# A change to a kernel

A Trainium2 kernel in raw Bass. Each change is traced through the code before it is run; then its result is given, and at the end why.

## The inputs

From the reference program:

~~~python
kernel_name = 'mk_vit_tower_cls_d2_tok_img1024_r4_85823e'
~~~

The reference program's inputs, by name, type and shape:

~~~text
x: float32 [8, 256, 64, 2]
cls_tok: float32 [1, 1, 256]
L0_tok_log_dt: float32 [256]
L0_tok_inv_A_real: float32 [256, 64]
L0_tok_A_imag: float32 [256, 64]
L0_tok_B_ri: float32 [256, 64, 2]
L0_attn_W_qkv: float32 [256, 768]
L0_attn_b_qkv: float32 [768]
L0_attn_W_proj: float32 [256, 256]
L0_attn_b_proj: float32 [256]
L0_ffn_Wr: float32 [256, 8]
L0_ffn_W1: float32 [8, 256, 384]
L0_ffn_W2: float32 [8, 384, 256]
L0_ffn_W3: float32 [8, 256, 384]
L1_attn_in_proj_w: float32 [768, 256]
L1_attn_in_proj_b: float32 [768]
L1_attn_out_proj_w: float32 [256, 256]
L1_attn_out_proj_b: float32 [256]
L1_attn_Qp_w: float32 [64, 256]
L1_attn_Qp_b: float32 [64]
L1_attn_Kp_w: float32 [64, 256]
L1_attn_Kp_b: float32 [64]
L1_attn_Vp_w: float32 [256, 256]
L1_attn_Vp_b: float32 [256]
L1_attn_lam: float32 []
L1_attn_ff1_w: float32 [1024, 256]
L1_attn_ff1_b: float32 [1024]
L1_attn_ff2_w: float32 [256, 1024]
L1_attn_ff2_b: float32 [256]
L1_attn_ln1_g: float32 [256]
L1_attn_ln1_b: float32 [256]
L1_attn_ln2_g: float32 [256]
L1_attn_ln2_b: float32 [256]
L1_ffn_w_gate: float32 [704, 256]
L1_ffn_w_up: float32 [704, 256]
L1_ffn_w_down: float32 [256, 704]
~~~

## The kernel

This version passes the check below. Parts that the changes do not touch are left out, as marked.

~~~python
import math
from contextlib import ExitStack
import concourse.bass as bass
from concourse import mybir
ALU = mybir.AluOpType
ACT = mybir.ActivationFunctionType
AX = mybir.AxisListType
F32 = mybir.dt.float32
I32 = mybir.dt.int32
U32 = mybir.dt.uint32
ds = bass.ds
P = 128
# ... lines 13 to 16 left out
TOK = HID + 1
KC = SEQ // P
# ... lines 19 to 24 left out
        self.base, self.before, self.n = 0, 0, 0
    def begin(self):
        self.before, self.n = self.base + self.n, 0
# ... lines 28 to 78 left out
def tokenizer(nc, mem, io, loads, sem, sb, pb):
# ... lines 80 to 103 left out
    ps = pb("tk_ps", [P, 8, 512])
# ... lines 105 to 108 left out
    (loaded, x_in, vst, pst, chain, g_re, g_im, g_sb, g_ps, w16, powers16, powers_v, powers_p, powers_a, u_re, u_im,
     u_act, q_block, k_ps, k_sb, t_ps, t_sb, begun, cls_in, fetched, eye, emptied) = (sem("tk_" + n) for n in (
# ... lines 111 to 122 left out
    with nc.Block() as block:
        @block.sync
        def _(sp):
# ... lines 126 to 135 left out
            for dst, src in loads:
                sp.dma_start(dst, src).then_inc(fetched, 16)
# ... lines 138 to 146 left out
        def _(act):
# ... lines 148 to 158 left out
            def take(k, p):
                act.wait_ge(k_ps, k + 1)
# ... lines 161 to 179 left out
        def _(pool):
# ... lines 181 to 239 left out
            def block_im(k, p, first):
                s.unit(k)
                if not first:
                    pool.wait_ge(k_ps, k - 1)
# ... lines 244 to 260 left out
        def _(dve):
# ... lines 262 to 334 left out
            def block_re(k, p, first):
                s.unit(k)
                if not first:
                    dve.wait_ge(k_ps, k - 1)
# ... lines 339 to 359 left out
        def _(pe):
            def products(k, p, first):
# ... lines 362 to 379 left out
                last.then_inc(k_ps, 1)
# ... lines 381 to 416 left out
        src, r, b = src[:, t, :], rstd[:, t:t + 1], nmr[:, t:t + 1]
    else:
        src, r, b = src[:, ds(t, 1), :], rstd[:, ds(t, 1)], nmr[:, ds(t, 1)]
    return nc.scalar.activation(out, src, ACT.Identity, bias=b, scale=r)
# ... lines 421 to 423 left out
        src, m, r = h[:, t, :], mv[:, t, 0:1], rstd[:, t:t + 1]
    else:
        src, m, r = h[:, ds(t, 1), :], mv[:, ds(t, 1), 0], rstd[:, ds(t, 1)]
# ... lines 427 to 445 left out
def banded_attention(nc, mem, w, d, loads, sem, sb, pb):
# ... lines 447 to 451 left out
    xT = sb("ba_xT", [P, 2, KC, TOK])
# ... lines 453 to 457 left out
    S = sb("ba_s", [P, 2, 2, TOK])
# ... lines 459 to 464 left out
    on = sb("ba_on", [P, 2, SEQ])
# ... lines 466 to 473 left out
    ps = pb("ba_ps", [P, 8, 512])
    XB, QB, KB, VB, CB, YB = 0, 1, 3, 5, 6, 7
# ... lines 476 to 482 left out
    with nc.Block() as block:
        @block.sync
        def _(sp):
# ... lines 486 to 490 left out
            for dst, src in loads:
                sp.dma_start(dst, src).then_inc(z["fetched"], 16)
            sp.wait_ge(z["fetched"], 16 * len(loads))
        @block.gpsimd
        def _(pool):
# ... lines 496 to 501 left out
            def front(u, p):
                if not isinstance(u, int):
                    pool.wait_ge(z["k_ps"], u - 1)
                nc.gpsimd.tensor_copy(xT[:, p, :, 0:1], xTc[:, :, ds(u, 1)]).then_inc(z["xc_ready"], 1)
# ... lines 506 to 530 left out
        def _(act):
# ... lines 532 to 534 left out
            def queries(u, p):
                act.wait_ge(z["x_ps"], u + 1)
                nc.scalar.activation(xT[:, p, :, 1:TOK], ps[:, XB, :].rearrange("p (k t) -> p k t", k=KC),
                                     ACT.Copy).then_inc(z["xt_ready"], 1)
                act.wait_ge(z["q_ps"], u + 1)
                for m in range(KC):
                    nc.scalar.activation(qT[:, p, m, :], ps[:, QB + m, 0:TOK], ACT.Identity,
                                         bias=w["bqk"][:, m:m + 1]).then_inc(z["qk_sb"], 1)
                    nc.scalar.activation(qc[:, m, ds(u, 1)], ps[:, QB + m, 0:1], ACT.Identity,
                                         bias=w["bqk"][:, m:m + 1])
            def keys(u):
                act.wait_ge(z["k_ps"], u + 1)
                for m in range(KC):
                    nc.scalar.activation(kT[:, ds(u, 1), m, :], ps[:, KB + m, 0:TOK], ACT.Identity,
                                         bias=w["bqk"][:, KC + m:KC + m + 1]).then_inc(z["qk_sb"], 1)
# ... lines 550 to 581 left out
            act.wait_ge(z["mc_ready"], 1)
# ... lines 583 to 595 left out
        def _(dve):
# ... lines 597 to 614 left out
            def values(u):
                dve.wait_ge(z["v_ps"], u + 1)
                tt(v[:, ds(u, 1), :, :] if not isinstance(u, int) else v[:, u],
                   ps[:, VB, :].rearrange("p (c d) -> p c d", c=2), bc(w["bv"][:, :], 1, 2), ALU.add
                   ).then_inc(z["v_sb"], 1)
# ... lines 620 to 678 left out
            nc.vector.tensor_reduce(nm[0:BATCH, 0, 0:1], Sc, AX.X, ALU.max, negate=True
                                    ).then_inc(z["mc_ready"], 1)
# ... lines 681 to 700 left out
        def _(pe):
# ... lines 702 to 718 left out
            def queries(u, p):
                pe.wait_ge(z["xt_ready"], u + 1)
                pe.wait_ge(z["xc_ready"], u + 1)
                if not isinstance(u, int) or u:
                    pe.wait_ge(z["s_sb"], u)
                features(u, p, 0)
                features(u, p, 1).then_inc(z["q_ps"], 1)
            def values(u, p):
                for t in range(2):
                    for k in range(KC):
                        last = nc.tensor.matmul(ps[:, VB, t * SEQ:(t + 1) * SEQ], xT[:, p, k, 1 + t * P:1 + (t + 1) * P],
                                                w["qkv"][:, k, 2 * SEQ:3 * SEQ],
                                                start=(k == 0), stop=(k == KC - 1))
                last.then_inc(z["v_ps"], 1)
# ... lines 733 to 800 left out
            def body(u, p, first, more):
# ... lines 802 to 817 left out
                features(u + 1, 1 - p, 3).then_inc(z["k_ps"], 1)
# ... lines 819 to 824 left out
            features(0, 0, 3).then_inc(z["k_ps"], 1)
# ... lines 826 to 853 left out
def high_part(eng, out, src):
    return eng.tensor_scalar(out.bitcast(I32), src.bitcast(I32), HIGH, None, ALU.bitwise_and)
def split_product(nc, out, lhs, rhs, start, stop):
    for i, (a, b) in enumerate(((0, 0), (0, 1), (1, 0))):
        last = nc.tensor.matmul(out, lhs[a], rhs[b], start=start and i == 0,
                                stop=stop and i == 2)
    return last
NE, HD = 8, 384
# ... lines 862 to 868 left out
def routed_experts(nc, mem, w, d, loads, sem, sb, pb):
# ... lines 870 to 882 left out
    before = sb("ex_before", [P, P])
# ... lines 884 to 916 left out
    xT = sb("ex_xT", [P, 2, KC, P])
    sl = sb("ex_sl", [P, 2, HD])
# ... lines 919 to 922 left out
    ps = pb("ex_ps", [P, 8, 512])
    LB, RB = 4, 3
    GROUPS = ((0, 2), (2, 4), (4, 8), (8, 12), (12, TILES))
# ... lines 926 to 936 left out
    with nc.Block() as block:
        @block.sync
        def _(sp):
            for dst, src in loads:
                sp.dma_start(dst, src).then_inc(z["fetched"], 16)
# ... lines 942 to 995 left out
        def _(act):
            cp = nc.scalar.activation
            for u in range(BATCH + 1):
# ... lines 999 to 1001 left out
                cols = BATCH if u == BATCH else 2 * P
# ... lines 1003 to 1018 left out
            for t in range(NT):
# ... lines 1020 to 1022 left out
                cp(sl[:, t % 2, :], ps[:, GB + t % 2, 0:HD], ACT.Silu).then_inc(z["sl_ready"], 1)
# ... lines 1024 to 1029 left out
        def _(dve):
# ... lines 1031 to 1041 left out
            def choose(g):
                lo, hi = GROUPS[g]
# ... lines 1044 to 1064 left out
            def place_rows(g):
                lo, hi = GROUPS[g]
# ... lines 1067 to 1210 left out
            def hidden(t):
# ... lines 1212 to 1215 left out
                tt(hid[:, t % 2, :], sl[:, t % 2, :], ps[:, UB + t % 2, 0:HD], ALU.mult).then_inc(z["hid_ready"], 1)
# ... lines 1217 to 1243 left out
        def _(pe):
            mm = nc.tensor.matmul
# ... lines 1246 to 1265 left out
            def ranks(g):
                lo, hi = GROUPS[g]
# ... lines 1268 to 1336 left out
def fused_attention(nc, mem, w, d, loads, sem, sb, pb):
    ident, zt, h = mem["ident"], mem["z"], mem["h"]
    pos_i, share, y_rows = mem["pos_i"], mem["share"], d["y_rows"]
    NH, DH, R, KEEP, FILL = 16, 16, 64, 51, 5
# ... lines 1341 to 1344 left out
    LONG = 16 * TOK
# ... lines 1346 to 1353 left out
    xT = sb("fa_xT", [P, 2, KC, TOK])
    qf = sb("fa_qf", [P, 2, KC, TOK])
    kf = sb("fa_kf", [P, KC, TOK])
    qhl = sb("fa_qhl", [P, 2, KC, TOK])
    khl = sb("fa_khl", [P, 2, KC, TOK])
    qs = sb("fa_qs", [P, 2, LONG], F32R)
    ks = sb("fa_ks", [P, 2, LONG + 1], F32R)
# ... lines 1361 to 1408 left out
    v2all = qs[:, 0, 0:BATCH * 2 * SEQ].bitcast(F32).rearrange(
        "p (b c n) -> p b c n", b=BATCH, c=2)
    ps = pb("fa_ps", [P, 8, 512])
    SB, ST, CB, FB = 0, 4, 6, 7
# ... lines 1413 to 1419 stand in the diff
             "rsb_in", "cn_ready", "cc_ready", "proj_ps", "z_added", "fetched", "s2c_in", "m2c_ready", "e2c_ready", "wkc_ready",
# ... lines 1421 to 1432 stand in the diff
        body(0, 0, True, True, True, True)
        with eng.Fori(0, 2) as i:
# ... lines 1435 to 1438 left out
    def slots(strips):
        return strips[:, :, 0:LONG].rearrange("r p (h n) -> r p h n", h=NH)
    def head(j, lo, n):
        return slice(j * TOK + lo, j * TOK + lo + n)
    def group(g):
        return slice(8 * g, 8 * g + 8)
    with nc.Block() as block:
        @block.sync
        def _(sp):
# ... lines 1448 to 1453 left out
            def sparse_class_values(u, p):
                if not isinstance(u, int) or u:
                    sp.wait_ge(z["v2c_in"], 16 * u)
                if not isinstance(u, int) or u >= 2:
                    sp.wait_ge(z["proj_ps"], u - 1)
# ... lines 1459 to 1485 stand in the diff
                    sp.wait_ge(z["st_ps"], N * (u - 1))
                sp.dma_start(slots(qs)[TOPS:P, p, group(g), 1:TOK].bitcast(F32), mT[:, g, :]).then_inc(z["m_in"], 16)
# ... lines 1488 to 1491 left out
            def values_out(u, p):
                sp.wait_ge(z["v2_taken"], 2 * u + 2)
                dst = d["fa_v2"][u] if isinstance(u, int) else d["fa_v2"][ds(u, 1)].rearrange("o p c n -> (o p) c n")
                sp.dma_start(dst, v2[:, p]).then_inc(z["v2_out"], 16)
            def sums_out(u, p):
# ... lines 1497 to 1499 left out
                sp.dma_start(d["fa_sum"].rearrange("j (c n) -> j c n", c=QUADS), cx[DH:P:STRIP, p, :, :]).then_inc(z["sm_out"], 16)
# ... lines 1501 to 1521 left out
            def all_values():
                sp.wait_ge(z["v2_out"], 16 * BATCH)
                sp.wait_ge(z["st_ps"], N * (BATCH - 1))
# ... lines 1525 to 1538 stand in the diff
                else:
                    all_class_scores()
# ... lines 1541 to 1546 left out
                shares_in(u)
                if more:
# ... lines 1549 to 1560 stand in the diff
            class_values(0, 0)
            sparse_class_values(0, 0)
# ... lines 1563 to 1569 left out
        def _(pool):
# ... lines 1571 to 1606 left out
            step(g.tensor_scalar(w["bqk"][:, 0:KC], w["bqk"][:, 0:KC], 0.25, None, ALU.mult))
# ... lines 1608 to 1611 left out
            reciprocal_deviation(nc, pool, mem, s, (slice(CLS, TILES),))
            shift(nc, pool, mem, s, (slice(CLS, TILES),))
# ... lines 1614 to 1624 left out
                                 pattern=[[-128, KC], [16, NH]], channel_multiplier=-1))
            def base(u):
# ... lines 1627 to 1637 stand in the diff
                    pool.wait_ge(z["ck_ps"], u)
                pool.wait_ge(z["q_taken"], KC * (u + 1))
                pool.wait_ge(z["k_taken"], KC * (u + 1))
                g.tensor_tensor(qblk[:, :, :], qf[:, p, :, 0:1].broadcast_to([P, KC, NH]), dm[:, :, :], ALU.mult
                                ).then_inc(z["blk_ready"], 1)
                g.tensor_tensor(kblk[:, :, :], kf[:, :, 0:1].broadcast_to([P, KC, NH]), dm[:, :, :], ALU.mult
                                ).then_inc(z["blk_ready"], 1)
            def class_values(u, p):
# ... lines 1646 to 1648 left out
                g.tensor_tensor(vblk[0:NH, p, :, 0:DH], vcb[:, :].rearrange("k (h d) -> k h d", h=NH),
                                bc(ident[0:NH, 0:NH], 2, DH), ALU.mult).then_inc(z["vblk_ready"], 1)
# ... lines 1651 to 1662 left out
            def low_maxima(u, k):
                pool.wait_ge(z["nmh_ready"], 2 * u + k + 1)
                g.tensor_tensor(nms[:, :, k, 1], nm[:, :, group(k)], nms[:, :, k, 0], ALU.subtract
# ... lines 1666 to 1676 stand in the diff
                if more:
                    class_values(u + 1, 1 - p)
                share_weights(u)
                if more:
                    low_maxima(u + 1, 0)
                if three:
# ... lines 1683 to 1689 stand in the diff
            pool.wait_ge(z["xnc_ready"], 1)
            step(g.memset(zt[:, CLS, :], 0.0))
            step(g.tensor_tensor(zt[0:BATCH, CLS, :], xnc[0:BATCH, :], sbo[0:BATCH, :], ALU.add))
            step(g.memset(vblk[:, :, :, :], 0.0))
            step(g.tensor_copy(vblk[0:NH, 0, :, DH], ident[0:NH, 0:NH]))
            step(g.tensor_copy(vblk[0:NH, 1, :, DH], ident[0:NH, 0:NH]))
# ... lines 1696 to 1703 left out
        def _(act):
            cp = nc.scalar.activation
            cp(sg[:, 1:2], w["lam"][:, :], ACT.Exp, scale=-1.0).then_inc(z["ast"], 1)
            act.wait_ge(z["normc_ready"], 1)
            normalised(nc, mem, h, CLS, xnc[:, :]).then_inc(z["xnc_ready"], 1)
            def rows(u):
# ... lines 1710 to 1713 left out
                for t in range(2):
                    last = cp(xn[:, t, :], h[:, ds(2 * u + t, 1), :].rearrange("p o n -> p (o n)"), ACT.Identity, bias=dev[:, 1, t:t + 1],
                              scale=dev[:, 0, t:t + 1])
                last.then_inc(z["xn_ready"], 1)
            def turned_rows(u, p):
# ... lines 1719 to 1741 stand in the diff
                   ).then_inc(z["q2_taken"], 1)
                act.wait_ge(z["q2_ps"], 2 * u + 2)
                cp(k2[0:R, :], ps[0:R, SB + 1, 0:TOK], ACT.Identity, bias=w["bq2"][:, 1:2]).then_inc(z["q2_taken"], 1)
            def values(u, p, t):
                if t == 0 and (not isinstance(u, int) or u >= 2):
                    act.wait_ge(z["quad_ps"], QUADS * (u - 1))
                act.wait_ge(z["v_ps"], 2 * u + t + 1)
                cp(v[:, p, t, :, 0:DH], ps[:, FB, 0:SEQ].rearrange("p (h d) -> p h d", h=NH), ACT.Copy
                   ).then_inc(z["va_taken"], 1)
            def class_probs(u, p):
                act.wait_ge(z["mc_ready"], u + 1)
                if not isinstance(u, int) or u:
                    act.wait_ge(z["pt_ps"], u)
                cp(pc[:, :], ps[0:NH, SB, 0:TOK], ACT.Exp, bias=nmc[:, 0:1]).then_inc(z["pc_ready"], 1)
                if not isinstance(u, int) or u:
                    act.wait_ge(z["s2row_out"], 16 * u)
                cp(s2row[:, :], ps[0:1, SB + 1, 0:TOK], ACT.Copy).then_inc(z["s2row_ready"], 1)
                act.wait_ge(z["pc_ready"], u + 1)
                if not isinstance(u, int) or u >= 2:
                    act.wait_ge(z["quad_ps"], QUADS * (u - 1))
                cp(e0T[0:NH, p, SEQ:TOK], pc[:, 0:1], ACT.Copy).then_inc(z["e0_ready"], 1)
# ... lines 1763 to 1785 left out
            def sparse_probs(u):
# ... lines 1787 to 1789 left out
                for t in range(2):
                    last = cp(E2[:, t, 0:TOK], ps[:, ST + t, 0:TOK], ACT.Exp, bias=nm2[:, t:t + 1],
                              accum_out=sums2[:, t:t + 1])
                last.then_inc(z["e2_ready"], 1)
            def class_row_probs():
                act.wait_ge(z["m2c_ready"], 1)
                cp(E2c[:, 0:TOK], s2c[:, :], ACT.Exp, bias=nm2c[:, 0:1], accum_out=sums2c[:, 0:1]
# ... lines 1797 to 1803 left out
                act.wait_ge(z["wc_ps"], u + 1)
                cp(wTc[0:1, :], ps[0:1, FB, 0:2 * P], ACT.Copy).then_inc(z["wc_taken"], 1)
# ... lines 1806 to 1813 stand in the diff
                probs(u, 3)
                class_keys(u, p)
                probs(u, 4)
                if more:
                    sparse_operands(u + 1)
# ... lines 1819 to 1830 stand in the diff
                if not more:
                    class_row_probs()
# ... lines 1833 to 1845 left out
                if more:
                    sparse_probs(u + 1)
                    turned_maxima(u + 1, 0)
                    values(u + 1, 1 - p, 0)
                    values(u + 1, 1 - p, 1)
            act.wait_ge(z["xct_ps"], 1)
            cp(xTc[:, :, :], ps[:, CB, 0:KC * BATCH].rearrange("p (k b) -> p k b", k=KC), ACT.Copy
               ).then_inc(z["xct_sb"], 1)
            rows(0)
# ... lines 1855 to 1862 stand in the diff
            act.wait_ge(z["const_ready"], 1)
            class_probs(0, 0)
# ... lines 1865 to 1871 left out
        def _(dve):
# ... lines 1873 to 1902 left out
            def mix(u, part):
# ... lines 1904 to 1922 left out
                for t in range(2):
                    tile = ds(2 * u + t, 1)
                    mx(stt(h[:, tile, :], got[:, t, part, :].unsqueeze(1), share[:, part, tile], h[:, tile, :], ALU.mult,
                           ALU.add))
            def mix_all(u):
                for part in range(4):
                    mix(u, part)
# ... lines 1930 to 1932 left out
            s(nc.vector.memset(v[:, :, :, :, DH:STRIP], 0.0))
            s(nc.vector.memset(qs[ROWS:P, :, :].bitcast(F32), 0.0))
            s.wait()
            s(nc.vector.memset(v[:, :, :, :, DH:DH + 1], 1.0))
            s(nc.vector.memset(ks[0:ROWS, :, LONG:LONG + 1].bitcast(F32), 0.0))
            s.wait()
# ... lines 1939 to 1954 stand in the diff
                    dve.wait_ge(z["v2_out"], 16 * (u - 1))
                dve.wait_ge(z["va_taken"], 2 * u + t + 1)
                tt(v2[:, p, t, :], ps[:, FB, SEQ:2 * SEQ], w["bv2"][:, :], ALU.add).then_inc(z["v2_taken"], 1)
            def class_max(u):
                if not isinstance(u, int) or u:
                    dve.wait_ge(z["pc_ready"], u)
                dve.wait_ge(z["cq_ps"], u + 1)
                nc.vector.tensor_reduce(nmc[:, :], ps[0:NH, SB, 0:TOK], AX.X, ALU.max, negate=True
                                        ).then_inc(z["mc_ready"], 1)
            def head_max(u, j):
                if j == 0 and (not isinstance(u, int) or u):
                    dve.wait_ge(z["ck_ps"], u)
                    dve.wait_ge(z["nms_ready"], 2 * u)
                dve.wait_ge(z["s_ps"], N * u + j + 1)
                b = bank(j)
                nc.vector.tensor_reduce(nm[:, :, j], ps[:, b:b + 2, 0:TOK], AX.X, ALU.max, negate=True
                                        ).then_inc(z["max_done"], 1)
            def high_maxima(u, k):
                if not isinstance(u, int) or u:
                    dve.wait_ge(z["mt_ps"], 2 * u + k - 1)
                dve.wait_ge(z["max_done"], N * u + 8 * k + 8)
                high_part(nc.vector, nms[:, :, k, 0], nm[:, :, group(k)]).then_inc(z["nmh_ready"], 1)
            def sparse_max(u):
                dve.wait_ge(z["s2_ps"], u + 1)
                if not isinstance(u, int) or u:
                    dve.wait_ge(z["e2_ready"], u)
                nc.vector.tensor_reduce(nm2[:, :], ps[:, ST:ST + 2, 0:TOK], AX.X, ALU.max, negate=True
                                        ).then_inc(z["m2_ready"], 1)
# ... lines 1983 to 2035 left out
            def class_row_max():
                s(nc.vector.memset(E2c[:, TOK:W5], -1.0))
                dve.wait_ge(z["s2c_in"], 16)
                s(nc.vector.tensor_reduce(nm2c[:, :], s2c[:, :], AX.X, ALU.max, negate=True))
                s.wait()
                dve.sem_inc(z["m2c_ready"], 1)
            def class_row_weights():
                dve.wait_ge(z["e2c_ready"], 1)
                B8 = slice(0, BATCH)
# ... lines 2045 to 2053 left out
                for c in range(2):
                    s(tt(wcm[:, c], bc(ps[:, SB, c * BATCH:(c + 1) * BATCH], 1, BATCH), mem["eye8"][:, :, :], ALU.mult))
                s.wait()
                dve.sem_inc(z["wcm_ready"], 1)
            def body(u, p, first, more, two, three):
# ... lines 2059 to 2089 stand in the diff
                        if r == ROUNDS - 1:
                            keep_weights(u)
                if not more:
# ... lines 2093 to 2100 stand in the diff
            s.wait()
            dve.sem_inc(z["sbo_ready"], 1)
# ... lines 2103 to 2106 left out
            values(0, 0, 0)
            values(0, 0, 1)
            class_max(0)
            for j in range(N):
                head_max(0, j)
                if j % 8 == 7:
                    high_maxima(0, j // 8)
                if j == 9:
                    sparse_max(0)
# ... lines 2116 to 2121 left out
            s(tt(zt[0:BATCH, CLS, :], zt[0:BATCH, CLS, :], ps[0:BATCH, SB + 2, 0:SEQ], ALU.add))
# ... lines 2123 to 2128 left out
        def _(pe):
            mm = nc.tensor.matmul
            def turn_rows(u):
# ... lines 2132 to 2134 left out
                elif not isinstance(u, int) or u:
                    pe.wait_ge(z["pt_taken"], u)
                for k in range(KC):
                    for t in range(2):
# ... lines 2139 to 2154 stand in the diff
                    for k in range(KC):
                        last = mm(ps[0:R, SB + j, 0:TOK], w["qk2"][:, k, j * R:(j + 1) * R], xT[:, p, k, :],
                                  start=(k == 0), stop=(k == KC - 1))
                    last.then_inc(z["q2_ps"], 1)
            def values(u, p, t):
                if t == 0 and isinstance(u, int) and u == 0:
                    pe.wait_ge(z["x_taken"], 1)
                elif t == 0:
                    pe.wait_ge(z["mt_taken"], 2 * u + 1)
                else:
                    pe.wait_ge(z["va_taken"], 2 * u + 1)
                    pe.wait_ge(z["v2_taken"], 2 * u + 1)
                for k in range(KC):
                    last = mm(ps[:, FB, :], xT[:, p, k, 1 + t * P:1 + (t + 1) * P], w["v"][:, k, :], start=(k == 0),
                              stop=(k == KC - 1))
                last.then_inc(z["v_ps"], 1)
            def class_query(u):
                pe.wait_ge(z["q2_taken"], 2 * u + 2)
                pe.wait_ge(z["blk_ready"], 2 * u + 2)
                for c in range(KC):
                    mm(ps[0:NH, SB, 0:TOK], qblk[:, c, :], kf[:, c, :], start=(c == 0), stop=(c == KC - 1))
# ... lines 2176 to 2183 stand in the diff
                    pe.wait_ge(z["pc_ready"], u + 1)
# ... lines 2185 to 2190 stand in the diff
                              start=True, stop=True)
                last.then_inc(z["s_ps"], 1)
            def sparse_scores(u):
                if isinstance(u, int) and u == 0:
                    pe.wait_ge(z["sbo_ready"], 1)
                    pe.wait_ge(z["vc_ready"], 2)
                else:
                    pe.wait_ge(z["e_ready"], N * u)
                for t in range(2):
                    last = mm(ps[:, ST + t, 0:TOK], q2[:, 1 + t * P:1 + (t + 1) * P], k2[:, :], start=True, stop=True)
                last.then_inc(z["s2_ps"], 1)
            def turn_class_probs(u):
                pe.wait_ge(z["pc_ready"], u + 1)
                if isinstance(u, int) and u == 0:
                    pe.wait_ge(z["va_taken"], 2)
                    pe.wait_ge(z["v2_taken"], 2)
                elif isinstance(u, int) and u == 1:
# ... lines 2208 to 2215 left out
            def turn_maxima(u, k):
# ... lines 2217 to 2224 left out
                else:
                    pe.wait_ge(z["va_taken"], 2 * u + 2)
                    pe.wait_ge(z["v2_taken"], 2 * u + 2)
# ... lines 2228 to 2251 left out
            def quad(u, p, c):
                pe.wait_ge(z["e_ready"], N * u + 4 * c + 4)
                if c == 0:
# ... lines 2255 to 2257 left out
                    pe.wait_ge(z["va_taken"], 2 * u + 2)
# ... lines 2259 to 2289 left out
            def project(u, p, done=False):
# ... lines 2291 to 2295 left out
                pe.wait_ge(z["v2_taken"], 2 * u + 2)
                pe.wait_ge(z["v2c_in"], 16 * (u + 1))
                for t in range(2):
                    dst, cols = ps[:, FB, t * SEQ:(t + 1) * SEQ], slice(t * P, (t + 1) * P)
                    for k in range(2):
                        mm(dst, wT[:, k, cols], v2[:, p, k, :], start=(k == 0), stop=False)
                    mm(dst, wTc[:, cols], v2c[:, p, :], start=False, stop=False)
                    if done and t == 0:
                        pe.wait_ge(z["cn_ready"], u + 1)
                    for c in range(QUADS):
                        last = mm(dst, cx[:, p, c, cols], w["o"][:, c, :], start=False, stop=(c == QUADS - 1))
                last.then_inc(z["proj_ps"], 1)
            def class_rows():
                pe.wait_ge(z["wkc_ready"], 1)
                for c in range(2):
                    last = nc.tensor.transpose(ps[:, SB, c * BATCH:(c + 1) * BATCH], WKc[:, 1 + c * P:1 + (c + 1) * P],
# ... lines 2312 to 2315 left out
                for b in range(BATCH):
                    for c in range(2):
                        mm(ps[0:BATCH, SB + 2, 0:SEQ], wcm[:, c, b, :], v2all[:, b, c, :], start=(b + c == 0), stop=False)
                mm(ps[0:BATCH, SB + 2, 0:SEQ], d8[:, :], vc8[:, SEQ:2 * SEQ], start=False, stop=False)
            def body(u, p, first, more, two, three):
                for sl in range(SLOTS):
# ... lines 2322 to 2329 stand in the diff
                        class_keys(u, p)
                    if sl == 3 and more:
# ... lines 2332 to 2341 stand in the diff
                        turn_rows(u + 2)
                    if sl == 13:
                        turn_weights(u, more, two)
                    if sl == 14:
                        turn_class_weights(u)
                    if sl == 15 and more:
                        turn_maxima(u + 1, 0)
                    if sl == 16 and not more:
                        class_rows()
# ... lines 2351 to 2368 stand in the diff
            last.then_inc(z["vc_ps"], 1)
            pe.wait_ge(z["wo_ready"], 1)
            for c in range(QUADS):
                last = mm(ps[:, ST + 1, 0:SEQ], w["bvs"][:, c:c + 1].broadcast_to([P, P]), w["o"][:, c, :], start=(c == 0),
                          stop=(c == QUADS - 1))
            last.then_inc(z["sbo_ps"], 1)
            values(0, 0, 0)
            values(0, 0, 1)
            class_query(0)
            turn_class_probs(0)
            for j in range(N):
                head_scores(0, 0, j)
                if j == 9:
                    sparse_scores(0)
# ... lines 2383 to 2390 left out
def feed_forward(nc, mem, w, weights, own, loads, sem, sb, pb):
# ... lines 2392 to 2395 left out
    xT = sb("ff_xT", [P, 2, KC, P])
# ... lines 2397 to 2407 left out
    ps = pb("ff_ps", [P, 8, 512])
# ... lines 2409 to 2418 left out
    def part(u):
        return raw[:, (u - 1) * NB:u * NB, :] if isinstance(u, int) else raw[:, ds((u - 1) * NB, NB), :]
    with nc.Block() as block:
        @block.sync
        def _(sp):
            sp.dma_start(*own[-1]).then_inc(z["columns_in"], 16)
            for name, (dst, src) in zip(("f1_in", "f2_in"), weights):
                sp.dma_start(dst, src).then_inc(z[name], 16)
            for dst, src in own[:-1]:
                sp.dma_start(dst, src).then_inc(z["own_in"], 16)
            for dst, src in loads:
                sp.dma_start(dst, src).then_inc(z["fetched"], 16)
# ... lines 2431 to 2484 left out
        def _(act):
# ... lines 2486 to 2490 left out
            def turned(u, p):
                act.wait_ge(z["x_ps"], u + 1)
                for k in range(KC):
                    last = nc.scalar.activation(xT[:, p, k, :], ps[:, XB + p, k * P:(k + 1) * P], ACT.Identity,
                                                bias=w["gb1"][:, 1, k:k + 1], scale=w["gb1"][:, 0, k:k + 1])
                last.then_inc(z["xt_ready"], 1)
            def hidden(u, p):
                act.wait_ge(z["hid_ps"], u + 1)
                for f in range(NF):
                    nc.scalar.activation(hid[:, p, f, :], ps[:, HB + 2 * p + f // 4, (f % 4) * P:(f % 4 + 1) * P],
                                         ACT.Relu, bias=w["c1"][:, f:f + 1]).then_inc(z["hid_ready"], 1)
# ... lines 2502 to 2566 left out
        def _(pe):
            mm = nc.tensor.matmul
# ... lines 2569 to 2609 left out
    s(nc.vector.tensor_reduce(sc, src, AX.X, ALU.max, apply_absolute_value=True))
# ... lines 2611 to 2631 left out
def quantised_ffn(nc, mem, w, out, sem, sb, pb):
    h, ident = mem["h"], mem["ident"]
    HI = 704
# ... lines 2635 to 2645 left out
    xT = sb("qf_xT", [P, KC, P])
    sl = sb("qf_sl", [P, HI])
# ... lines 2648 to 2653 left out
    ps = pb("qf_ps", [P, 8, 512])
# ... lines 2655 to 2673 left out
    def more(u, ahead=1):
# ... lines 2675 to 2686 left out
        src = bank.rearrange("p (c r) -> p c r", c=2)
# ... lines 2688 to 2690 left out
    with nc.Block() as block:
# ... lines 2692 to 2836 left out
        def _(pe):
            mm = nc.tensor.matmul
# ... lines 2839 to 2841 left out
            for j in range(9):
                if j >= 7:
                    pe.wait_ge(z["wt_dve" if j % 2 == 0 else "wt_act"], 1)
                for a in range(2):
                    for b in range(2):
                        dst = ps[:, 1 + j % 7, (a * 2 + b) * P:(a * 2 + b + 1) * P]
                        if j < 6:
                            src = gu[:, j // 3, 2 * (j % 3) + b, a * P:(a + 1) * P]
                        else:
# ... lines 2851 to 2853 left out
                            dst = dst[0:n]
# ... lines 2855 to 3047 left out
~~~

## The check

Each version is built for the chip and then run in the instruction-level simulator with its race detector on. The run must end, and the outputs must be finite and agree with the reference within bounds. A version can fail by a data race, a semaphore race, a deadlock, NaN or inf, wrong values, a read of memory that it has not written, or a refusal by the build. The simulator fills memory that was never written with NaN and refuses most reads of bytes that still belong to an earlier tile.

## Change 1, to the kernel above

~~~diff
--- before.py
+++ after.py
@@ -1413,7 +1413,7 @@
     names = ("norm_ready", "pst", "vst", "vtop", "vfin", "ast", "sig_ready", "w_ready", "wo_ready", "sbo_ps", "sbo_ready", "const_ready",
              "xnc_ready", "xct_ps", "xct_sb", "vc_ps", "vc_ready", "vc_out", "vc_in", "v2c_in", "xn_ready", "zb_ready", "x_ps", "x_taken",
              "q_ps", "q_taken", "k_ps", "k_taken", "qh_ready", "kh_ready", "ql_ready", "kl_ready", "blk_ready", "vblk_ready",
-             "q_out", "k_out", "q_in", "k_in", "q2_ps", "q2_taken", "v_ps", "va_taken", "v2_taken", "v2_out", "cq_ps", "mc_ready",
+             "q_out0", "q_out1", "k_out0", "k_out1", "q_in0", "q_in1", "k_in0", "k_in1", "q2_ps", "q2_taken", "v_ps", "va_taken", "v2_taken", "v2_out", "cq_ps", "mc_ready",
              "pc_ready", "s2row_ready", "s2row_out", "s_ps", "max_done", "nmh_ready", "nms_ready", "mt_ps", "mt_taken", "m_in", "pt_ps",
              "pt_taken", "s2_ps", "m2_ready", "e2_ready", "wk_done", "wk_ready", "wt_ps", "wt_taken", "wc_ps", "wc_taken", "ck_ps",
              "e0_ready", "st_ps", "e_ready", "quad_ps", "cx_taken", "sm_out", "sm_in", "rs_ready", "rs_out",
@@ -1421,12 +1421,12 @@
              "wct_ps", "wcm_ready", "v2_in", "yc_ps", "dve_go", "pool_go", "pe_go",
              "at_ready", "got_c", "got_in", "vcomb", "mixed", "pnorm", "normc_ready")
     z = {n: sem("fa_" + n, n in ("got_c", "got_in")) for n in names}
-    ROUNDS_AT = {0: 1, 1: 1, 3: 1, 4: 1, 5: 1, 7: 1, 8: 1}
+    ROUNDS_AT = {0: 1, 1: 1, 3: 1, 4: 1, 6: 1, 7: 1, 8: 1}
     SLOTS = 18
     TURNED_AT = {0: (0,), 1: (1,), 2: (2, 3), 3: (4,), 4: (5,), 5: (6,), 6: (7, 8), 7: (9,), 8: (10,), 9: (11,), 10: (12,),
                  11: (13,), 12: (14,), 13: (15,)}
-    HEADS_AT = {10: (0, 1), 11: (2, 3), 12: (4, 5), 13: (6, 7), 14: (8, 9), 15: (10, 11), 16: (12, 13), 17: (14, 15)}
-    MAXES_AT = {11: (0, 1), 12: (2, 3), 13: (4, 5), 14: (6, 7), 15: (8, 9), 16: (10, 11), 17: (12, 13, 14, 15)}
+    HEADS_AT = {5: (0, 1), 6: (2,), 7: (3,), 8: (4, 5), 9: (6,), 10: (7,), 11: (8, 9), 12: (10,), 13: (11,), 14: (12,),
+                15: (13, 14), 16: (15,)}
     def bank(j):
         return SB + 2 * (j % 2)
     def staged(eng, body):
@@ -1459,27 +1459,42 @@
                 if isinstance(u, int) and u == 0:
                     sp.wait_ge(z["const_ready"], 1)
                 sp.dma_start(v2c[0:1, p, :], class_row(u)[:, SEQ:2 * SEQ]).then_inc(z["v2c_in"], 16)
-            def strips_out(u, p, part, a, ready, out, read):
-                sp.wait_ge(z[ready], u + 1)
+            def strips_out(u, p, part, a, c, ready, out, read):
+                sp.wait_ge(z[ready], 2 * u + c + 1)
                 if a == 0 and u >= 2:
                     sp.wait_ge(z[read], 32 * (part + 1) * (u - 1))
                 src, dst = (qhl, khl)[part], d["fa_qk"][part, p, a]
-                for c in range(KC):
-                    sp.dma_start(dst[:, 8 * c:8 * c + 8, :].rearrange("d h n -> h d n"), src[:, a, c, :]).then_inc(z[out], 16)
-            def strips_in(u, p, part, out, read):
-                sp.wait_ge(z[out], 64 * (u + 1))
+                sp.dma_start(dst[:, 8 * c:8 * c + 8, :].rearrange("d h n -> h d n"), src[:, a, c, :]).then_inc(z[out], 16)
+            def strips_in(u, p, part, c, out, read):
+                sp.wait_ge(z[out], 32 * (u + 1))
                 if u >= 2:
                     sp.wait_ge(z["st_ps"], N * (u - 1))
                 if u:
                     sp.wait_ge(z[read], 32 * (part + 1) * u)
+                cols = slice(8 * c * TOK, 8 * (c + 1) * TOK)
                 src = d["fa_qk"][part, p].rearrange("a d h n -> a d (h n)")
                 if part == 0:
                     for i in range(2):
-                        sp.dma_start(qs[2 * DH * i:2 * DH * (i + 1), p, :].bitcast(F32), src.rearrange("a d n -> (a d) n")
-                                     ).then_inc(z[read], 16)
+                        sp.dma_start(qs[2 * DH * i:2 * DH * (i + 1), p, cols].bitcast(F32),
+                                     src.rearrange("a d n -> (a d) n")[:, cols]).then_inc(z[read], 16)
                 else:
                     for i in range(4):
-                        sp.dma_start(ks[DH * i:DH * (i + 1), p, 0:LONG].bitcast(F32), src[i // 2]).then_inc(z[read], 16)
+                        sp.dma_start(ks[DH * i:DH * (i + 1), p, cols].bitcast(F32), src[i // 2][:, cols]
+                                     ).then_inc(z[read], 16)
+            def strips_of(u, p):
+                strips_out(u, p, 0, 0, 0, "qh_ready", "q_out0", "q_in0")
+                strips_out(u, p, 0, 1, 0, "ql_ready", "q_out0", "q_in0")
+                strips_out(u, p, 1, 0, 0, "kh_ready", "k_out0", "k_in0")
+                strips_out(u, p, 1, 1, 0, "kl_ready", "k_out0", "k_in0")
+                strips_out(u, p, 0, 0, 1, "qh_ready", "q_out1", "q_in1")
+                strips_out(u, p, 0, 1, 1, "ql_ready", "q_out1", "q_in1")
+                strips_out(u, p, 1, 0, 1, "kh_ready", "k_out1", "k_in1")
+                strips_out(u, p, 1, 1, 1, "kl_ready", "k_out1", "k_in1")
+            def strips_back(u, p):
+                strips_in(u, p, 0, 0, "q_out0", "q_in0")
+                strips_in(u, p, 1, 0, "k_out0", "k_in0")
+                strips_in(u, p, 0, 1, "q_out1", "q_in1")
+                strips_in(u, p, 1, 1, "k_out1", "k_in1")
             def max_rows(u, p, g):
                 sp.wait_ge(z["mt_taken"], 2 * u + g + 1)
                 if not isinstance(u, int) or u >= 2:
@@ -1525,14 +1540,10 @@
                 sp.dma_start(v2all, d["fa_v2"].rearrange("b p c n -> p b c n")).then_inc(z["v2_in"], 16)
             def body(u, p, more):
                 if more:
-                    strips_out(u + 1, 1 - p, 0, 0, "qh_ready", "q_out", "q_in")
-                    strips_out(u + 1, 1 - p, 0, 1, "ql_ready", "q_out", "q_in")
-                    strips_out(u + 1, 1 - p, 1, 0, "kh_ready", "k_out", "k_in")
+                    strips_of(u + 1, 1 - p)
                 max_rows(u, p, 1)
                 if more:
-                    strips_out(u + 1, 1 - p, 1, 1, "kl_ready", "k_out", "k_in")
-                    strips_in(u + 1, 1 - p, 0, "q_out", "q_in")
-                    strips_in(u + 1, 1 - p, 1, "k_out", "k_in")
+                    strips_back(u + 1, 1 - p)
                     class_values(u + 1, 1 - p)
                     class_scores(u + 1)
                     sparse_class_values(u + 1, 1 - p)
@@ -1549,12 +1560,8 @@
                     values_out(u + 1, 1 - p)
             for dst, src in loads:
                 sp.dma_start(dst, src).then_inc(z["fetched"], 16)
-            strips_out(0, 0, 0, 0, "qh_ready", "q_out", "q_in")
-            strips_out(0, 0, 0, 1, "ql_ready", "q_out", "q_in")
-            strips_out(0, 0, 1, 0, "kh_ready", "k_out", "k_in")
-            strips_out(0, 0, 1, 1, "kl_ready", "k_out", "k_in")
-            strips_in(0, 0, 0, "q_out", "q_in")
-            strips_in(0, 0, 1, "k_out", "k_in")
+            strips_of(0, 0)
+            strips_back(0, 0)
             sp.wait_ge(z["vc_ready"], 2)
             sp.dma_start(d["fa_vc"], vc8[:, :]).then_inc(z["vc_out"], 16)
             sp.wait_ge(z["vc_out"], 16)
@@ -1627,11 +1634,11 @@
                 pool.wait_ge(z["xn_ready"], u + 1)
                 g.tensor_tensor(zt[:, ds(2 * u, 2), :], xn[:, :, :], bc(sbo[:, :], 1, 2), ALU.add
                                 ).then_inc(z["zb_ready"], 1)
-            def low_parts(u, p):
-                pool.wait_ge(z["qh_ready"], u + 1)
-                g.tensor_tensor(qhl[:, 1], qf[:, p], qhl[:, 0], ALU.subtract).then_inc(z["ql_ready"], 1)
-                pool.wait_ge(z["kh_ready"], u + 1)
-                g.tensor_tensor(khl[:, 1], kf[:, :, :], khl[:, 0], ALU.subtract).then_inc(z["kl_ready"], 1)
+            def low_parts(u, p, c):
+                pool.wait_ge(z["qh_ready"], 2 * u + c + 1)
+                g.tensor_tensor(qhl[:, 1, c], qf[:, p, c], qhl[:, 0, c], ALU.subtract).then_inc(z["ql_ready"], 1)
+                pool.wait_ge(z["kh_ready"], 2 * u + c + 1)
+                g.tensor_tensor(khl[:, 1, c], kf[:, c, :], khl[:, 0, c], ALU.subtract).then_inc(z["kl_ready"], 1)
             def class_blocks(u, p):
                 if not isinstance(u, int) or u:
                     pool.wait_ge(z["cq_ps"], u)
@@ -1666,11 +1673,12 @@
                                 ).then_inc(z["nms_ready"], 1)
             def body(u, p, first, more, two, three):
                 if more:
-                    low_parts(u + 1, 1 - p)
+                    low_parts(u + 1, 1 - p, 0)
+                    low_parts(u + 1, 1 - p, 1)
+                    class_blocks(u + 1, 1 - p)
                 if not first:
                     shared_context(u - 1, 1 - p)
                 if more:
-                    class_blocks(u + 1, 1 - p)
                     base(u + 1)
                 if two:
                     deviations(u + 2)
@@ -1683,7 +1691,8 @@
                     routed_rows(u + 3)
                 if more:
                     low_maxima(u + 1, 1)
-            low_parts(0, 0)
+            low_parts(0, 0, 0)
+            low_parts(0, 0, 1)
             class_blocks(0, 0)
             pool.wait_ge(z["sbo_ready"], 1)
             base(0)
@@ -1719,23 +1728,21 @@
                 act.wait_ge(z["x_ps"], u + 1)
                 cp(xT[:, p, :, 0:1], xTc[:, :, ds(u, 1)], ACT.Copy)
                 cp(xT[:, p, :, 1:TOK], ps[:, FB, :].rearrange("p (k t) -> p k t", k=KC), ACT.Copy).then_inc(z["x_taken"], 1)
-            def queries(u, p):
-                if not isinstance(u, int) or u >= 2:
-                    act.wait_ge(z["ql_ready"], u - 1)
+            def queries(u, p, c):
+                if c == 0 and (not isinstance(u, int) or u >= 2):
+                    act.wait_ge(z["ql_ready"], 2 * (u - 1))
                     act.wait_ge(z["blk_ready"], 2 * u - 2)
                     act.wait_ge(z["ck_ps"], u - 1)
-                for c in range(KC):
-                    act.wait_ge(z["q_ps"], KC * u + c + 1)
-                    cp(qf[:, p, c, :], ps[:, SB + c, 0:TOK], ACT.Identity, bias=w["bqk"][:, c:c + 1], scale=0.25
-                       ).then_inc(z["q_taken"], 1)
-            def keys(u):
-                if not isinstance(u, int) or u:
-                    act.wait_ge(z["kl_ready"], u)
+                act.wait_ge(z["q_ps"], KC * u + c + 1)
+                cp(qf[:, p, c, :], ps[:, SB + c, 0:TOK], ACT.Identity, bias=w["bqk"][:, c:c + 1], scale=0.25
+                   ).then_inc(z["q_taken"], 1)
+            def keys(u, c):
+                if c == 0 and (not isinstance(u, int) or u):
+                    act.wait_ge(z["kl_ready"], 2 * u)
                     act.wait_ge(z["blk_ready"], 2 * u)
-                for c in range(KC):
-                    act.wait_ge(z["k_ps"], KC * u + c + 1)
-                    cp(kf[:, c, :], ps[:, SB + 2 + c, 0:TOK], ACT.Identity, bias=w["bqk"][:, KC + c:KC + c + 1]
-                       ).then_inc(z["k_taken"], 1)
+                act.wait_ge(z["k_ps"], KC * u + c + 1)
+                cp(kf[:, c, :], ps[:, SB + 2 + c, 0:TOK], ACT.Identity, bias=w["bqk"][:, KC + c:KC + c + 1]
+                   ).then_inc(z["k_taken"], 1)
             def sparse_operands(u):
                 act.wait_ge(z["q2_ps"], 2 * u + 1)
                 cp(q2[0:R, :], ps[0:R, SB, 0:TOK], ACT.Identity, bias=w["bq2"][:, 0:1], scale=0.125
@@ -1806,8 +1813,9 @@
             def body(u, p, first, more, two, three):
                 probs(u, 0)
                 if more:
-                    queries(u + 1, 1 - p)
-                    keys(u + 1)
+                    for c in range(KC):
+                        queries(u + 1, 1 - p, c)
+                        keys(u + 1, c)
                 probs(u, 1)
                 turned_maxima(u, 1)
                 probs(u, 2)
@@ -1819,12 +1827,12 @@
                 probs(u, 5)
                 take_quad(u, p, 0)
                 probs(u, 6)
+                if more:
+                    class_probs(u + 1, 1 - p)
                 probs(u, 7)
                 probs(u, 8)
                 probs(u, 9)
                 take_quad(u, p, 1)
-                if more:
-                    class_probs(u + 1, 1 - p)
                 probs(u, 10)
                 if two:
                     rows(u + 2)
@@ -1855,8 +1863,9 @@
             act.wait_ge(z["xct_sb"], 1)
             turned_rows(0, 0)
             act.wait_ge(z["w_ready"], 1)
-            queries(0, 0)
-            keys(0)
+            for c in range(KC):
+                queries(0, 0, c)
+                keys(0, c)
             sparse_operands(0)
             values(0, 0, 0)
             values(0, 0, 1)
@@ -1939,16 +1948,16 @@
             dve.sem_inc(z["const_ready"], 1)
             TOP_STEPS = 2 * (2 * ROUNDS + 1) + 5
             st = Steps(dve, z["vtop"], TOP_STEPS)
-            def high_queries(u, p):
+            def high_queries(u, p, c):
                 if not isinstance(u, int) or u:
-                    dve.wait_ge(z["q_out"], 64 * u)
-                dve.wait_ge(z["q_taken"], KC * (u + 1))
-                high_part(nc.vector, qhl[:, 0], qf[:, p]).then_inc(z["qh_ready"], 1)
-            def high_keys(u):
+                    dve.wait_ge(z["q_out0" if c == 0 else "q_out1"], 32 * u)
+                dve.wait_ge(z["q_taken"], KC * u + c + 1)
+                high_part(nc.vector, qhl[:, 0, c], qf[:, p, c]).then_inc(z["qh_ready"], 1)
+            def high_keys(u, c):
                 if not isinstance(u, int) or u:
-                    dve.wait_ge(z["k_out"], 64 * u)
-                dve.wait_ge(z["k_taken"], KC * (u + 1))
-                high_part(nc.vector, khl[:, 0], kf[:, :, :]).then_inc(z["kh_ready"], 1)
+                    dve.wait_ge(z["k_out0" if c == 0 else "k_out1"], 32 * u)
+                dve.wait_ge(z["k_taken"], KC * u + c + 1)
+                high_part(nc.vector, khl[:, 0, c], kf[:, c, :]).then_inc(z["kh_ready"], 1)
             def values(u, p, t):
                 if t == 0 and (not isinstance(u, int) or u >= 2):
                     dve.wait_ge(z["proj_ps"], u - 1)
@@ -2059,31 +2068,31 @@
                 st.unit(u)
                 rounds = iter(range(ROUNDS))
                 for sl in range(SLOTS):
-                    if sl == 1 and more:
-                        high_queries(u + 1, 1 - p)
-                    if sl == 2 and more:
-                        high_keys(u + 1)
+                    if more:
+                        for j in HEADS_AT.get(sl - 1, ()):
+                            head_max(u + 1, j)
+                            if j % 8 == 7:
+                                high_maxima(u + 1, j // 8)
+                    if sl in (1, 2) and more:
+                        high_queries(u + 1, 1 - p, sl - 1)
+                        high_keys(u + 1, sl - 1)
                     if sl in (2, 3) and two:
                         mix(u + 2, sl - 2)
+                    if sl == 5 and more:
+                        class_max(u + 1)
+                    elif sl == 5:
+                        class_row_max()
                     if sl in (5, 6) and two:
                         mix(u + 2, sl - 3)
                     if sl == 6 and not first:
                         add_attention(u - 1)
                     if sl == 7 and not first:
                         statistics(u - 1)
-                    if sl == 8 and more:
-                        class_max(u + 1)
-                    elif sl == 8:
-                        class_row_max()
-                    if more:
-                        for j in MAXES_AT.get(sl, ()):
-                            head_max(u + 1, j)
-                            if j % 8 == 7:
-                                high_maxima(u + 1, j // 8)
-                            if j in (13, 15):
-                                values(u + 1, 1 - p, (j - 13) // 2)
-                            if j == 9:
-                                sparse_max(u + 1)
+                    if sl == 15 and more:
+                        sparse_max(u + 1)
+                    if sl == 17 and more:
+                        values(u + 1, 1 - p, 0)
+                        values(u + 1, 1 - p, 1)
                     for _ in range(ROUNDS_AT.get(sl, 0)):
                         r = next(rounds)
                         keep(u, r)
@@ -2093,8 +2102,9 @@
                     class_row_weights()
                 shares(u)
                 st.end()
-            high_queries(0, 0)
-            high_keys(0)
+            for c in range(KC):
+                high_queries(0, 0, c)
+                high_keys(0, c)
             mix_all(1)
             dve.wait_ge(z["sbo_ps"], 1)
             s(stt(sbo[:, :], w["bo"][:, :], sg[:, 0:1], ps[:, ST + 1, 0:SEQ], ALU.mult, ALU.add))
@@ -2139,16 +2149,15 @@
                         last = nc.tensor.transpose(ps[:, FB, k * 2 * P + t * P:k * 2 * P + (t + 1) * P],
                                                    xn[:, t, k * P:(k + 1) * P], ident[:, :])
                 last.then_inc(z["x_ps"], 1)
-            def projected(u, p, j, name):
+            def projected(u, p, j, c, name):
                 pe.wait_ge(z["x_taken"], u + 1)
-                if not isinstance(u, int) or u:
+                if c == 0 and (not isinstance(u, int) or u):
                     pe.wait_ge(z["max_done"], N * u + j - 1)
-                for c in range(KC):
-                    lo = (KC * j + c) * P
-                    for k in range(KC):
-                        last = mm(ps[:, SB + 2 * j + c, 0:TOK], w["qk"][:, k, lo:lo + P], xT[:, p, k, :],
-                                  start=(k == 0), stop=(k == KC - 1))
-                    last.then_inc(z[name], 1)
+                lo = (KC * j + c) * P
+                for k in range(KC):
+                    last = mm(ps[:, SB + 2 * j + c, 0:TOK], w["qk"][:, k, lo:lo + P], xT[:, p, k, :],
+                              start=(k == 0), stop=(k == KC - 1))
+                last.then_inc(z[name], 1)
             def sparse_operands(u, p):
                 pe.wait_ge(z["q_taken"], KC * (u + 1))
                 for j in range(2):
@@ -2176,8 +2185,8 @@
                 mm(ps[0:1, SB + 1, 0:TOK], q2[0:R, 0:1], k2[0:R, :], start=True, stop=True).then_inc(z["cq_ps"], 1)
             def head_scores(u, p, j):
                 if j == 0:
-                    pe.wait_ge(z["q_in"], 32 * (u + 1))
-                    pe.wait_ge(z["k_in"], 64 * (u + 1))
+                    pe.wait_ge(z["q_in0"], 32 * (u + 1))
+                    pe.wait_ge(z["k_in0"], 64 * (u + 1))
                     pe.wait_ge(z["k_taken"], KC * (u + 1))
                     if isinstance(u, int) and u == 0:
                         pe.wait_ge(z["const_ready"], 2)
@@ -2185,6 +2194,9 @@
                     pe.wait_ge(z["s2row_ready"], u + 1)
                 elif j > 1:
                     pe.wait_ge(z["max_done"], N * u + j - 1)
+                if j == 8:
+                    pe.wait_ge(z["q_in1"], 32 * (u + 1))
+                    pe.wait_ge(z["k_in1"], 64 * (u + 1))
                 b = bank(j)
                 for t in range(2):
                     last = mm(ps[:, b + t, 0:WID], qs[0:TOPS, p, head(j, 1 + t * P, P)], ks[0:TOPS, p, head(j, 0, WID)],
@@ -2322,8 +2334,9 @@
                     for j in TURNED_AT.get(sl, ()):
                         turned_scores(u, p, j)
                     if sl == 0 and more:
-                        projected(u + 1, 1 - p, 0, "q_ps")
-                        projected(u + 1, 1 - p, 1, "k_ps")
+                        for c in range(KC):
+                            projected(u + 1, 1 - p, 0, c, "q_ps")
+                            projected(u + 1, 1 - p, 1, c, "k_ps")
                     if sl == 1:
                         turn_maxima(u, 1)
                     if sl == 2:
@@ -2332,10 +2345,10 @@
                         sparse_operands(u + 1, 1 - p)
                     if sl in (4, 7, 10, 14):
                         quad(u, p, {4: 0, 7: 1, 10: 2, 14: 3}[sl])
+                    if sl == 5 and more:
+                        class_query(u + 1)
                     if sl == 5 and not first:
                         project(u - 1, 1 - p)
-                    if sl == 8 and more:
-                        class_query(u + 1)
                     if sl == 11 and more:
                         turn_class_probs(u + 1)
                     if sl == 12 and two:
@@ -2351,18 +2364,19 @@
                     if more:
                         for j in HEADS_AT.get(sl, ()):
                             head_scores(u + 1, 1 - p, j)
-                            if j == 9:
-                                sparse_scores(u + 1)
-                    if sl in (15, 17) and more:
-                        values(u + 1, 1 - p, (sl - 15) // 2)
+                    if sl == 14 and more:
+                        sparse_scores(u + 1)
+                    if sl in (16, 17) and more:
+                        values(u + 1, 1 - p, sl - 16)
             pe.wait_ge(z["xnc_ready"], 1)
             for k in range(KC):
                 last = nc.tensor.transpose(ps[:, CB, k * BATCH:(k + 1) * BATCH], xnc[0:BATCH, k * P:(k + 1) * P],
                                            ident[0:BATCH, 0:BATCH])
             last.then_inc(z["xct_ps"], 1)
             turn_rows(0)
-            projected(0, 0, 0, "q_ps")
-            projected(0, 0, 1, "k_ps")
+            for c in range(KC):
+                projected(0, 0, 0, c, "q_ps")
+                projected(0, 0, 1, c, "k_ps")
             sparse_operands(0, 0)
             for k in range(KC):
                 last = mm(ps[0:BATCH, ST, :], xTc[:, k, :], w["v"][:, k, :], start=(k == 0), stop=(k == KC - 1))
~~~

### Trace

1. Hunks in order.
 - `names`: `q_out`, `k_out`, `q_in`, `k_in` each become a pair ending in 0 and 1.
 - Schedules: a round moves from slot 5 to 6. `HEADS_AT` now starts at slot 5, and `MAXES_AT` goes.
 - SP: `strips_out` and `strips_in` take a half `c` (DRAM `fa_qk`, SBUF `qs`/`ks` columns `8*c*TOK` to `8*(c+1)*TOK`). `strips_of` and `strips_back` run in the body and the prologue.
 - Pool: `low_parts` per `c`; `class_blocks` moves before `shared_context`.
 - ACT: `queries`/`keys` per `c`; `class_probs` moves from after `take_quad(u, p, 1)` to after `probs(u, 6)`.
 - DVE: `high_queries`/`high_keys` per `c` at slots 1 and 2; `class_max` at 5; head maxima one slot after their scores; `sparse_max` at 15; `values` at 17.
 - PE: `projected` per `c`; `head_scores` waits for half 0 at j = 0 and half 1 at j = 8; `class_query` at slot 5; `sparse_scores` at 14; `values` at 16 and 17.

2. Counts of the split semaphores. Per unit and half, `strips_out` runs for a = 0 and a = 1, so `q_out0` rises by 32. `strips_in` waits `32 * (u + 1)`, and `high_queries` waits `32 * u`, all earlier units: u = 0 has none, u = 1 waits 32, u = 7 waits 224. `q_in0` gets two DMAs, 32 a unit; `k_in0` gets four, 64 a unit. PE waits `32 * (u + 1)` and `64 * (u + 1)`, full totals. SP's `sp.wait_ge(z[read], 32 * (part + 1) * u)` keeps two units' increments from mixing. The DRAM slot p is reused after `32 * (part + 1) * (u - 1)`, which covers unit u - 2. These agree.

3. Does a `qhl` half get overwritten while still read? DVE writes `qhl[:, 0, c]` after that half's out count is complete, which includes the a = 1 DMA. That DMA waited for `ql_ready` at `2 * u + c + 1`, so Pool's read is past as well. Pool writes `qhl[:, 1, c]` after the new `qh_ready`. `khl` goes the same way. For `qf`, `queries` at c = 0 waits `ql_ready` at `2 * (u - 1)`, both halves of units to u - 2; for `kf`, `kl_ready` at `2 * u`. Those totals close `low_parts`' reads of both.

4. Projection order. PE issues q c0, k c0, q c1, k c1, and ACT reads in that order, so neither queue blocks the other. Banks 0 and 1 wait `max_done` at `N * u - 1` (head 14 read), banks 2 and 3 at `N * u`. The c = 1 trip follows its c = 0 trip on the same queue, so its bank is covered.

5. Does the early `class_query` deadlock? At slot 5 PE needs `q2_taken` and `blk_ready`. ACT's `sparse_operands(u + 1)` follows `probs(u, 4)`, whose scores come at slot 3. Pool's `class_blocks` needs `cq_ps`, `ck_ps` (`class_keys(u)`, issued before slot 3) and the taken counts, and no longer stands behind `shared_context`. `head_scores(u + 1, 0)` at slot 5 needs `pc_ready` and `s2row_ready`, from ACT after `probs(u, 6)`. Turned head 6 is issued at the top of slot 5, and DVE's `class_max` stands at slot 5 ahead of `add_attention`. No cycle shows in the printed lines; the bodies of `project` and `turned_scores` are partly left out.

6. Banks of the early heads. Head 0 writes banks 0 and 1 after ACT's last read of them (`pc_ready`, `s2row_ready`), and DVE's read precedes through `mc_ready`. Head 1 writes banks 2 and 3, with `k_taken` already full. Later heads wait `max_done` at `N * u + j - 1`. `sparse_scores` at slot 14 waits `e_ready` at `N * u`, in the argument's numbering, so the ST banks have been read out. Closed.

7. Which `ks` columns does each head read before the half 1 wait? The operand is `ks[0:TOPS, p, head(j, 0, WID)]`, with `head` returning `j * TOK + lo` onward for `WID` columns. `WID` is defined in lines left out. Its value can be bounded by other lines: `ks` is allocated `LONG + 1` columns wide, with `LONG = 16 * TOK`; column `LONG` is zeroed by `s(nc.vector.memset(ks[0:ROWS, :, LONG:LONG + 1].bitcast(F32), 0.0))`; the output is `ps[:, b + t, 0:WID]`, whereas readers take `0:TOK`. `qs` has no such extra column. That column has a use only if head 15 reads one past its own, so `WID = TOK + 1`.

8. Numbers, with HID = 256, so TOK = 257 and WID = 258 (two 128-row blocks plus the class column; the bound is the same for any TOK). Head 6 reads columns 1542 to 1799; 1799 is head 7's first, in half 0. Head 7 reads 1799 to 2056. Half 0's DMAs write `slice(0, 2056)`, that is 0 to 2055. Column 2056 is the first of half 1, `slice(8 * TOK, 16 * TOK)`, whose DMAs increment `k_in1`. PE waits for `k_in1` only under `if j == 8:`, after head 7 has been issued.

9. Does anything else order half 1's arrival before head 7? Head 7 waits only `max_done` at `N * u + 6`, which counts DVE reads of heads 0 to 5. Those rest on `q_in0` and `k_in0`. SP issues half 0's k DMAs before half 1's and waits nowhere for `k_in0` to imply `k_in1`. The Trainium skill's DMA page says that completion is not FIFO per issuing engine and that the ordering available is the completion semaphore. Between heads 0 and 7, slots 6 to 10 carry turned scores and quads of unit u, whose waits concern unit u. In the prologue, heads 0 to 7 run in a row with nothing between. No printed line closes it.

10. Consequence. PE's read of `ks` rows in column 2056 and the DMA write of that column are unordered in every unit, including the prologue. The extra product lands in PSUM column 257, which the maxima over `0:TOK` do not read, so values would not move. In the prologue the rows of that column that the DMA fills have had no earlier write, so a late DMA would also make it an unwritten read; in units 2 and later it holds old data.

11. Remaining place: the `qs` operand takes `head(j, 1 + t * P, P)`, at most column 7 * 257 + 256 = 2055 for head 7, inside half 0. Only the k side crosses.

12. Weighing: the split counts and the earlier slots hold in the printed lines. The widened k operand of head 7 crosses into the half whose semaphore has not been waited for. The missing order exists on every schedule, while an unwritten read depends on timing. The forecast is a data race between the half 1 `ks` DMA and `head_scores` at j = 7.

Verdict before the run: it fails with a data race (chance of passing: 8 in 100).

### Result

The version failed with a data race.

~~~text
RaceCondition: Single-core race (core 0)
READ(fa_ks) without proper synchronization with prior op WRITE(fa_ks) that updates fa_k_in1 to 16, but this READ only waited on fa_k_in1 >= 0 since its last clear or decrement (16 increments before that are not counted). The prior op is SDMA packets on HWDGE queue of SP (qSPDynamicHW) engines 0,1,2,3,4,5,6,7,8,9,10,11,12,13,14,15 (#156 on engine 0).
Prior Instruction I-7006 :  SP DMACopy wait:S[fa_k_out1]>=32 out=[dt.float32@fa_ks_set+2056:[[8226, 16], [1, 2056]]] in=[dt.float32@fa_qk_rows_set+265224:[[4112, 16], [1, 2056]]] queue=qSPDynamicHW mode=Copy oob_is_err=True cce_op=AluOpType.bypass single_packet=False ant_dge_precooked=True  update:S[fa_k_in1]+=16
Current Instruction I-10665 :  PE Matmult wait:S[fa_max_done]>=6 out=[dt.float32@fa_ps_set+1024:[[4096, 128], [1, 258]]] in=[dt.float32r@fa_ks_set+1799:[[8226, 126], [1, 258]], dt.float32r@fa_qs_set+1800:[[8224, 126], [1, 128]]] start_tensor_calc=True stop_tensor_calc=True tile_size=(128, 128) tile_position=(0, 0) 
~~~

## Trying a fix

Step 8 found it: the PE read of `fa_ks` from +1799 over 258 columns ends at 2056, where the SP write I-7006 starts. `fa_max_done`>=6 marks head 7, issued before the `k_in1` wait at j = 8; the wait belongs at j = 7.

~~~diff
--- before.py
+++ after.py
@@ -2195,5 +2195,5 @@
                 elif j > 1:
                     pe.wait_ge(z["max_done"], N * u + j - 1)
-                if j == 8:
+                if j == 7:
                     pe.wait_ge(z["q_in1"], 32 * (u + 1))
                     pe.wait_ge(z["k_in1"], 64 * (u + 1))
~~~

Head 7 then waits for the full 64 a unit on `k_in1`, and heads 8 to 15 follow on the same PE queue. Heads 0 to 6 stay in columns 0 to 1799 and still need half 0 only. No count changes. In the body SP issues half 1 after `max_rows(u, p, 1)`, which needs slot 1 of PE, so no cycle shows before slot 10. The remaining risk is a second fault in the rearranged slots that this race hid. Chance of passing: 83 in 100.

The patched version passed the check.

The pass confirms that waiting before head 7 removes the reported race and that the order of waits still completes in the simulator; the patched version was not run on a chip. It cures the fault and gives up head 7's overlap with half 1. The `q_in1` wait moves with it though head 7's `qs` operand ends at 2055, so it could have stayed at j = 8. The other slot moves were not tested alone.

## Why change 1 failed

The deciding rule is the one on the Trainium skill's DMA page: the ordering available is the completion semaphore, and only the full completion count means that all the data has landed. Half 0's count says nothing of half 1, even when SP issued both.

Before the change, j == 0 waited for the whole of `k_in`, which covered every column that the DMAs write, so head 7's operand, one column wider than its head, was harmless.

On a chip. The access would be unordered too. The extra product, however, goes to PSUM column 257, and the printed reader of the scores, `head_max`, takes `0:TOK`, so wrong results are unlikely there (not run).

The trace in hindsight. Steps 7 to 9 decided it, and they hold: the operand width, the crossing at column 2056, and the missing wait before j = 7.

Step 7 inferred `WID` from the allocation and the zeroed column, since its definition is left out; the printed 258 confirms it. The message confirms the unit 0 case of step 9. Step 10's claim for every unit rests on the same code but is not named in the message.

Step 5 rested partly on left-out bodies; the patched version's pass shows no deadlock in the simulator. Step 10's unwritten read was not reported, and its first-write claim rests partly on left-out lines.

To carry over. When one completion semaphore is split by column ranges, compute the first and last column of every operand, widened ones included, and put the wait for each part before the first use that touches any of its columns.
